# A change to a kernel

A Trainium2 kernel in raw Bass. Each change is traced through the code before it is run; then its result is given, and at the end why.

## The inputs

From the reference program:

~~~python
kernel_name = 'mk_lm_tower_d2_tok_ids768_r4_d96c30'
~~~

The reference program's inputs, by name, type and shape:

~~~text
x: int32 [16, 256]
L0_tok_embedding: float32 [8000, 192]
L0_tok_pos_enc: float32 [256, 192]
L0_tok_ln_g: float32 [4, 192]
L0_tok_ln_b: float32 [4, 192]
L0_tok_Win: float32 [4, 384, 192]
L0_tok_b_in: float32 [4, 384]
L0_tok_convw: float32 [4, 192, 4]
L0_tok_convb: float32 [4, 192]
L0_tok_Wd: float32 [4, 192, 192]
L0_tok_bd: float32 [4, 192]
L0_tok_WB: float32 [4, 192, 192]
L0_tok_bB: float32 [4, 192]
L0_tok_WC: float32 [4, 192, 192]
L0_tok_bC: float32 [4, 192]
L0_tok_Wout: float32 [4, 192, 192]
L0_tok_bout: float32 [4, 192]
L0_attn_Wq: float32 [192, 768]
L0_attn_Wk: float32 [192, 768]
L0_attn_Wv: float32 [192, 384]
L0_attn_Wg: float32 [192, 384]
L0_attn_Wo: float32 [384, 192]
L0_attn_gn_weight: float32 [384]
L0_attn_gn_bias: float32 [384]
L0_ffn_slots: float32 [64, 192]
L0_ffn_scale: float32 [64]
L0_ffn_fc1_weight: float32 [64, 192, 768]
L0_ffn_fc1_bias: float32 [64, 768]
L0_ffn_fc2_weight: float32 [64, 768, 192]
L0_ffn_fc2_bias: float32 [64, 192]
L0_ffn_norm_weight: float32 [192]
L1_attn_qkv_w: float32 [576, 192]
L1_attn_qkv_b: float32 [576]
L1_attn_qkv_B: float32 [576, 192]
L1_attn_proj_w: float32 [192, 192]
L1_attn_proj_b: float32 [192]
L1_attn_proj_B: float32 [192, 192]
L1_ffn_fc1_w: float32 [768, 192]
L1_ffn_fc1_b: float32 [768]
L1_ffn_fc2_w: float32 [192, 768]
L1_ffn_fc2_b: float32 [192]
L1_ffn_gate_pair: float32 [6, 2, 192]
L1_ffn_atom_in_w: float32 [5, 768, 192]
L1_ffn_atom_in_b: float32 [5, 768]
L1_ffn_atom_out_w: float32 [5, 192, 768]
L1_ffn_atom_out_b: float32 [5, 192]
L1_ffn_balance_bias: float32 [6, 2]
~~~

## The kernel

This version passes the check below. Parts that the changes do not touch are left out, as marked.

~~~python
from contextlib import ExitStack
import concourse.bass as bass
import numpy as np
from concourse import mybir
F32 = mybir.dt.float32
I32 = mybir.dt.int32
ALU = mybir.AluOpType
ACT = mybir.ActivationFunctionType
AX_X = mybir.AxisListType.X
P = 128
B, S, D = 16, 256, 192
V = 8000
L = 4
# ... lines 14 to 16 left out
GT = 4
NG = TILES // GT
GB = 2
N = GT * P
EPS = 1e-5
# ... lines 22 to 38 left out
NCLS, NATOMS = 6, 5
CT_N = NCLS * B
def build(nc, A, out, slot_out):
    ctx = ExitStack()
    with ctx:
# ... lines 44 to 47 left out
        banks = ctx.enter_context(nc.psum_tensor("banks", [P, 8, 512], F32))
# ... lines 49 to 231 left out
        s_tr = sem("transposed_in_psum")
# ... lines 233 to 247 left out
        s_res = sem("residual_updated")
# ... lines 249 to 263 left out
        s_rres = sem("retention_residual_updated")
# ... lines 265 to 309 left out
        s_cres = sem("mixture_residual_updated")
# ... lines 311 to 313 left out
        s_jp = sem("shared_bank_filled")
# ... lines 315 to 327 left out
        s_fw = sem("ffn_weights_loaded")
        s_atom = sem("atom_weights_loaded")
        s_clsg = sem("class_rows_gathered")
# ... lines 331 to 348 left out
        def wait(eng, s_, v):
            if not isinstance(v, int) or v > 0:
                eng.wait_ge(s_, v)
        def ln_stats(dve, q, t0, mul=1.0, add=EPS):
            for i in range(GT):
                dve.bn_stats(st[:, i, :], X[:, t0 + i, :]).then_inc(s_stat, 1)
            dve.wait_ge(s_stat, q * (2 * GT) + GT)
            dve.memset(wait_slot[:, :], 0.0)
            for i in range(GT):
                dve.bn_aggr(mv[:, i, :], st[:, i, :]).then_inc(s_stat, 1)
            dve.wait_ge(s_stat, q * (2 * GT) + 2 * GT)
            dve.tensor_scalar(vare[:, :], mv[:, :, 1], mul, add, ALU.mult, ALU.add).then_inc(s_var, 1)
        def ln_rstd(pool, q):
            pool.wait_ge(s_var, q + 1)
            pool.tensor_tensor(rstd[:, :], vare[:, :], mhalf[:, 0:GT], ALU.pow).then_inc(s_rstd, 1)
        def ln_apply(dve, q, t0, free=None):
            dve.wait_ge(s_rstd, q + 1)
            dve.wait_ge(*(free or (s_tr, q * 2)))
            for i in range(GT):
                dve.tensor_scalar(xn[:, i, :], X[:, t0 + i, :], mv[:, i, 0:1], rstd[:, i:i + 1],
                                  ALU.subtract, ALU.mult).then_inc(s_xn, 1)
        def transpose_group(pe, q, tq=None):
            pe.wait_ge(s_xn, (q + 1) * GT)
            pe.wait_ge(s_hT, (q if tq is None else tq) * 2)
            for k in range(2):
                for i in range(GT):
                    ins = pe.transpose(banks[0:HD, k, i * P:(i + 1) * P], xn[:, i, k * HD:(k + 1) * HD], ident[:, :])
                ins.then_inc(s_tr, 1)
# ... lines 377 to 381 left out
        NT = L * NG
        def run_tok(eng, body):
            for j in range(-2, NG - 2):
                body(j, j % 2, {d for d in range(-2, 3) if 0 <= j - d < NT})
            with eng.Fori((NG - 2) // 2, (NT - 2) // 2) as i:
                for h in range(2):
                    body(2 * i + h, h, set(range(-2, 3)))
            for j in range(NT - 2, NT + 2):
                body(j, j % 2, {d for d in range(-2, 3) if 0 <= j - d < NT})
# ... lines 391 to 393 left out
        TOK_DONE = NT * GT
# ... lines 395 to 401 left out
        Q_MIX = NT + NG
        AW = 6 * 16
        Q_ATT = Q_MIX + NG
        JOBS_FIRST = 2 + 2 * QC + GT + 2
        JOBS = 2 * QC + GT + 2 + 2
        CLS_VAR, CLS_NORMS = 3, 7
        FW = 10 * 16
        ATOMS_W = 8 * 16
        Q_FFN = Q_ATT + NG
        ATOM_ROLE = [(0, slice(2 * a, 2 * a + 2)) for a in range(3)] + [(1, slice(a, NCLS, 2)) for a in range(2)]
        def classes(x, which):
            return x.rearrange("p (n b) -> p n b", n=NCLS)[:, which, :]
# ... lines 414 to 441 left out
        JOBS_TAIL = JOBS_FIRST + JOBS * (NG - 1) - 1 - 2 + 2
# ... lines 443 to 451 left out
        def more(i):
            return not isinstance(i, int) or i < NG - 1
# ... lines 454 to 467 left out
        def _(sp):
# ... lines 469 to 494 left out
            for dst, name in ((wqk, "wqk"), (wv1, "wv1"), (wp1, "wp1"), (qkb, "qkb")):
                sp.wait_ge(s_res, TOK_DONE)
# ... lines 497 to 499 left out
            sp.wait_ge(s_rres, 2 * NG)
            for dst, name in ((w1f, "w1f"), (w2f, "w2f"), (b1f, "b1f"), (atom_b1, "atom_b1"), (atom_b2, "atom_b2"),
                              (gates, "gates"), (balance, "balance")):
                sp.dma_start(dst, A[name]).then_inc(s_fw, 16)
            sp.dma_start(b2f, A["b2f"].rearrange("(o d) -> o d", o=1).broadcast_to((P, D))).then_inc(s_fw, 16)
            sp.dma_start(atom_in[RING], A["atom_in"][RING]).then_inc(s_fw, 16)
            sp.dma_start(atom_out[RING], A["atom_out"][RING]).then_inc(s_fw, 16)
# ... lines 507 to 521 left out
            sp.wait_ge(s_je, JOBS_TAIL + 1)
            for n in range(NCLS):
                sp.dma_start(cls_x[n * B:(n + 1) * B, :], X[n:n + 1, ::2, :]).then_inc(s_clsg, 16)
            rows_out = out.rearrange("(t p) d -> p t d", p=P)
            with sp.Fori(0, NG) as g:
                sp.wait_ge(s_eres, 2 * g + 2)
                for t in range(GT):
                    lo = NCLS if t % 2 == 0 else 0
# ... lines 530 to 532 left out
            for n in range(NCLS):
                sp.dma_start(out.rearrange("(b t) d -> t b d", b=B)[n], fin[1][n * B:(n + 1) * B, :]).then_inc(s_out, 16)
            sp.wait_ge(s_out, 16 * (TILES + NCLS))
        @block.gpsimd
        def _(pool):
# ... lines 538 to 554 left out
                                            ).then_inc(s_gath[g], 16)
            gather(0)
            gather(1)
            pool.wait_ge(s_sl, 1)
            pool.tensor_tensor(sln2[:, 1:2], sln2[:, 0:1], mhalf[0:SLOTS, 0:1], ALU.pow).then_inc(s_slr, 1)
            def step(j, par, on):
                if 2 in on:
                    pool.wait_ge(s_hc, j - 1)
                    wait(pool, s_yp, j - 2)
                    pool.tensor_tensor(hsum, hc[:, 0, :], hc[:, 1, :], ALU.add).then_inc(s_hsum, 1)
                if isinstance(j, int) and j + 4 < NG:
                    gather(j + 4)
                if -2 in on:
                    ln_rstd(pool, j + 2)
                    q = j + 2
                    pool.wait_ge(s_xn, (q + 1) * GT)
                    if isinstance(q, int) and q == 0:
                        pool.wait_ge(s_vec, 32)
# ... lines 573 to 578 stand in the diff
                    for h in range(H0):
                        for w in range(2):
                            n = 12 * g + 2 * h + w
                            pool.wait_ge(s_rot, 3 * n + 3)
                            pool.tensor_tensor(qk[w][h % 2], qk[w][h % 2], swp[w], ALU.add).then_inc(s_radd, 1)
                        if h == 1 and prev:
                            pool.wait_ge(s_gn, GN_STEPS * (g - 1) + GN_VAR)
                            pool.tensor_tensor(grs, gvar, mhalf[:, 0:2 * NCH], ALU.pow).then_inc(s_grs, 1)
                        if h == 4 and not (isinstance(g, int) and g == NG - 1):
                            ln_rstd(pool, NT + g + 1)
# ... lines 589 to 595 stand in the diff
                    ln_rstd(pool, Q_MIX + i)
                    pool.wait_ge(s_n2c, i + 1)
                    pool.tensor_tensor(rn, n2c, mhalf[:, 0:GT], ALU.pow).then_inc(s_rn, 1)
            run_mix(mix)(pool)
            def add_bias(g, q0, bias, done):
                pool.wait_ge(s_xn, GT * (q0 + g + 1))
                xg = X[:, bass.ds(g * GT, GT), :]
                pool.tensor_tensor(xg, xg, bias.rearrange("p (o d) -> p o d", o=1).broadcast_to((P, GT, D)),
                                   ALU.add).then_inc(done, 1)
            def separate_keys(U, u, par, keys_out):
                b, c = u // QG, u % QG
                first = c * HG % TH
                pool.wait_ge(s_je, keys_out)
                wait(pool, s_p1, HG * (U - 1))
                k = qkT[par][QC + c * HG // TH][:, b * S:(b + 1) * S]
                pool.tensor_tensor(kd[u % 2], k.rearrange("p (o s) -> p o s", o=1).broadcast_to((QT, HG, S)),
                                   own_rows[:, first:first + HG].rearrange("p (h o) -> p h o", o=1)
                                   .broadcast_to((QT, HG, S)), ALU.mult).then_inc(s_kd, 1)
            def att(g, par, base, jobs):
                for u in range(UN):
                    U = UN * g + u
                    if u + 1 < UN:
                        separate_keys(U + 1, u + 1, par, base)
                    elif (UN - 2, 0) in jobs:
                        separate_keys(U + 1, 0, 1 - par, base + jobs[UN - 2, 0][2] + 1)
                    pool.wait_ge(s_rd, U + 1)
                    pr = probs[u % 2].rearrange("p h n s -> p (h n) s")
                    pool.tensor_tensor(pr, pr, rden1[u % 2].rearrange("p (a o) -> p a o", o=1).broadcast_to((P, HG * 2, S)),
                                       ALU.mult).then_inc(s_pn, 1)
                    if u == 2 and (UN - 1, 1) in jobs:
# ... lines 626 to 642 stand in the diff
                pool.tensor_tensor(crs[:, sl], cpw[:, sl], mhalf[0:CT_N, sl], ALU.pow).then_inc(s_crs, 1)
            with pool.Fori(2, NG) as g:
                ln_rstd(pool, Q_FFN + g)
                add_bias(g, Q_FFN, b2f, s_b2f)
        @block.vector
        def _(dve):
            dve.wait_ge(s_idx, 16)
            dve.tensor_scalar(tok_neg[:, :], tok_i[:, :], 0.0, float(V), ALU.is_lt, ALU.mult).then_inc(s_fix, 1)
            dve.wait_ge(s_fix, 1)
            dve.tensor_tensor(tok_fix[:, :], tok_neg[:, :], tok_i[:, :], ALU.add).then_inc(s_fix, 1)
            dve.wait_ge(s_fix, 2)
            dve.tensor_scalar(tok_neg[:, :], tok_fix[:, :], float(V - 1), 0.0, ALU.min, ALU.max).then_inc(s_fix, 1)
            dve.wait_ge(s_fix, 3)
            dve.tensor_copy(tok_fix[:, :], tok_neg[:, :]).then_inc(s_fix, 1)
            for u in upad:
                dve.memset(u[:, :, :, 0:TAPS - 1], 0.0).then_inc(s_pads, 1)
            dve.wait_ge(s_vec, 32)
            dve.tensor_scalar(vec[:, :, V_NBD:V_NBD + 2], vec[:, :, V_BD:V_BD + 2], -1.0, None,
# ... lines 661 to 697 left out
            def residual_part(j):
# ... lines 699 to 703 left out
                for i in range(GT):
                    xt = X[:, bass.ds(j % NG * GT + i, 1), :].rearrange("p a d -> p (a d)")
                    dve.scalar_tensor_tensor(xt, banks[:, 2 + i // 2, (i % 2) * D:(i % 2 + 1) * D],
                                             ysum[:, i:i + 1], xt,
                                             ALU.mult, ALU.add).then_inc(s_res, 1)
            def step(j, par, on):
                if 2 in on:
                    scan_part(j - 2)
                if 1 in on:
                    conv_part(j - 1, 1 - par)
                if 2 in on:
                    residual_part(j - 2)
                if -2 in on:
                    q = j + 2
                    if isinstance(q, int) and q < NG:
                        dve.wait_ge(s_gath[q], 16 * GT)
                        for b in range(GB):
                            xb = X[:, q * GT + 2 * b:q * GT + 2 * b + 2, :]
                            dve.tensor_tensor(xb, xb, pos[:, :, :], ALU.add).then_inc(s_emb, 1)
                        dve.wait_ge(s_emb, (q + 1) * GB)
                    else:
# ... lines 725 to 730 stand in the diff
                head = H0 * g + h
                dst = qk[w][h % 2]
                ps = banks[:, 2 + w, :]
                dve.wait_ge(s_qkp, n + 1)
                if not isinstance(g, int) or head >= 2:
                    dve.wait_ge(s_sp, 2 * (head - 1))
                if not isinstance(g, int) or n >= 2:
                    dve.wait_ge(s_radd, n - 1)
                def v(x):
                    return x.rearrange("p (b t) -> p b t", b=GB)
                def tab(x):
                    return x.rearrange("p (o t) -> p o t", o=1).broadcast_to((x.shape[0], GB, S))
                dve.tensor_tensor(v(dst), v(ps), tab(rot_cos[w]), ALU.mult).then_inc(s_rot, 1)
                for lo, hi in ((0, 64), (64, 0)):
                    dve.tensor_tensor(v(swp[w][lo:lo + 64, :]), v(ps[hi:hi + 64, :]), tab(rot_sin[w][hi:hi + 64, :]),
                                      ALU.mult).then_inc(s_rot, 1)
            def apply_mask(g, h):
                head = H0 * g + h
                for b in range(GB):
                    dve.wait_ge(s_sp, 2 * head + b + 1)
                    if not isinstance(g, int) or head >= 2:
# ... lines 752 to 768 left out
            def gn_var(g):
# ... lines 770 to 775 left out
                dve.scalar_tensor_tensor(gvar, gs[:, :, 1], EPS, gmsq, ALU.add, ALU.subtract).then_inc(s_gn, 1)
# ... lines 777 to 798 left out
            def ret_residual(g):
                dve.wait_ge(s_rop, g + 1)
                for i in range(2):
                    xt = X[:, bass.ds(g * GT + 2 * i, 2), :]
                    dve.tensor_tensor(xt, banks[:, i, 0:2 * D].rearrange("p (t d) -> p t d", t=2), xt,
                                      ALU.add).then_inc(s_rres, 1)
            def ret(g, cur, prev):
                for h in range(H0):
                    if cur:
                        rotary(g, h, 0)
                        rotary(g, h, 1)
                        if h >= 1:
                            apply_mask(g, h - 1)
                    if prev and h == 0:
                        gn_stats(g - 1)
                    if prev and h == 1:
                        gn_var(g - 1)
                    if prev and h == 2:
                        gn_apply(g - 1)
# ... lines 818 to 830 stand in the diff
                dve.wait_ge(s_lt, 2 * g + 1)
                dve.reduce_max(mx, banks[0:SLOTS, 2, :].rearrange("p (b t) -> p b t", b=GB), AX_X).then_inc(s_mx, 1)
                dve.wait_ge(s_mx, g + 1)
                wait(dve, s_E, 2 * g)
                dve.tensor_scalar(nmx, mx, -1.0, None, ALU.mult).then_inc(s_nmx, 1)
                dve.wait_ge(s_lt, 2 * g + 2)
                lg = banks[:, 3, 0:GT * SLOTS].rearrange("p (t s) -> p t s", t=GT)
                dve.reduce_max(cmx, lg, AX_X).then_inc(s_cmx, 1)
                dve.wait_ge(s_cmx, g + 1)
                wait(dve, s_trc, g)
                dve.tensor_tensor(Cl, lg, per_tile(cmx, SLOTS), ALU.subtract).then_inc(s_sub, 1)
            def per_tile(x, n):
                return x.rearrange("p (t o) -> p t o", o=1).broadcast_to((P, GT, n))
            def mix_stats(i):
                ln_stats(dve, Q_MIX + i, i * GT, 1.0 + EPS, EPS * EPS)
            def weighted_norm(i, par):
                q = Q_MIX + i
                dve.wait_ge(s_rstd, q + 1)
# ... lines 849 to 866 left out
            def unit_tokens(i, par):
                dve.wait_ge(s_rn, i + 1)
                dve.wait_ge(s_tr, 2 * (Q_MIX + i))
# ... lines 870 to 873 left out
                dve.reciprocal(rden, den).then_inc(s_rden, 1)
                dve.wait_ge(s_rden, g + 1)
                wait(dve, s_trY, g)
                for b in range(GB):
                    dve.tensor_scalar(yv[:, b, :], banks[0:SLOTS, 6, b * D:(b + 1) * D], rden[:, b:b + 1], None,
                                      ALU.mult).then_inc(s_yv, 1)
            def mix(i, par, cur, prev):
                if more(i):
                    mix_stats(i + 1)
                if prev:
                    combine_weights(i - 1)
                    slot_inputs(i - 1)
                if more(i):
                    weighted_norm(i + 1, 1 - par)
                    clamp_squares(i + 1)
                if cur:
                    shift_logits(i)
                if more(i):
# ... lines 892 to 898 stand in the diff
            run_mix(mix)(dve)
            def bias_fc1(n, r):
                dve.wait_ge(s_ht, n + 1)
                wait(dve, s_gl, n - 1)
                dve.tensor_tensor(hb[r % 2].rearrange("p (c b) -> p c b", c=FC),
                                  banks[:, 4 + r % 2, 0:FC * B].rearrange("p (c b) -> p c b", c=FC),
                                  b1[:, bass.ds(n, 1), :].rearrange("p o c -> p c o").broadcast_to((P, FC, B)),
                                  ALU.add).then_inc(s_hb, 1)
            def slot(n, r, k):
                if not isinstance(n, int) or n >= 1:
                    bias_fc1(n - 1, (r - 1) % RING)
                dve.wait_ge(s_fc1, n + 1)
                wait(dve, s_ht, n - 1)
                dve.tensor_copy(hraw[r % 2], banks[0:B, 2 * (r % 2):2 * (r % 2) + 2, :].rearrange("p a n -> p (a n)")
                                [:, 0:FF]).then_inc(s_hr, 1)
            run_slots(dve, slot)
            bias_fc1(SLOTS - 1, RING - 1)
            def combine(g, par, cur, prev):
                if cur:
                    wait(dve, s_co, g - 1)
# ... lines 919 to 924 stand in the diff
                        xt = X[:, bass.ds((g - 1) * GT + 2 * i, 2), :]
                        dve.tensor_tensor(xt, banks[:, 2 * (1 - par) + i, 0:2 * D].rearrange("p (t d) -> p t d", t=2), xt,
                                          ALU.add).then_inc(s_cres, 1)
            dve.wait_ge(s_y2a, 16)
            run_combine(dve, combine)
            def job_wait(n):
                dve.wait_ge(s_jp, n + 1)
            def values(par, t, n, bank=6):
                job_wait(n)
                dve.tensor_tensor(va[par][:, t, :, ::2, :],
                                  banks[:, bank, 0:D].rearrange("p (a h d) -> p a h d", h=2, d=HD1),
                                  vb1.rearrange("p (a h d) -> p a h d", h=2, d=HD1), ALU.add).then_inc(s_je, 1)
            def norm_stats(g):
                ln_stats(dve, Q_ATT + g, g * GT)
            def norm_apply(g, *free):
                ln_apply(dve, Q_ATT + g, g * GT, free)
            def att_residual(g, b, n):
                job_wait(n)
                dve.wait_ge(s_pb, g + 1)
                xt = X[:, bass.ds(g * GT + 2 * b, 2), :]
                dve.tensor_tensor(xt, banks[:, 6, 0:2 * D].rearrange("p (t d) -> p t d", t=2), xt,
                                  ALU.add).then_inc(s_je, 1)
# ... lines 947 to 950 left out
            def att(g, par, base, jobs):
                for u in range(UN):
# ... lines 953 to 956 left out
                        dve.reduce_max(smx[:, h, :], banks[:, h, :].rearrange("p (n m) -> p n m", n=2), AX_X).then_inc(s_smx, 1)
                        dve.wait_ge(s_smx, n)
                        dve.tensor_scalar(neg_max[:, 2 * h:2 * h + 2], smx[:, h, :], -1.0, None, ALU.mult).then_inc(s_neg, 1)
                    def job(k):
                        if (u, k) in jobs:
                            kind, item, n = jobs[u, k]
                            if kind == "v":
                                values(1 - par, item, base + n)
                            elif kind == "proj":
                                att_residual(g - item, item, base + n)
                    if u or not isinstance(g, int) or g:
                        keep_transposed(U - 1, (u - 1) % 2)
                    job(0)
                    dve.wait_ge(s_ex, 2 * HG * (U + 1))
                    dve.reciprocal(rden1[u % 2], den1[u % 2]).then_inc(s_rd, 1)
                    job(1)
                    if u == 2 and (UN - 1, 1) in jobs:
# ... lines 974 to 984 stand in the diff
            norm_apply(1, s_jp, 2)
            dve.wait_ge(s_da, 2)
            for t in range(GT):
# ... lines 988 to 994 stand in the diff
                    ln_apply(dve, Q_FFN, 0, (s_jp, JOBS_TAIL))
                else:
                    ln_apply(dve, Q_FFN + g, g * GT, (s_tr, 2 * (Q_ATT + g)))
            cls_n_done = [0]
            def cls_link(ins):
                cls_n_done[0] += 1
                ins.then_inc(s_cls, 1)
                dve.wait_ge(s_cls, cls_n_done[0])
            def over(x, n):
                return x.rearrange("p (s o) -> p s o", o=1).broadcast_to((CT_N, x.shape[1], n))
            def class_norm():
                dve.wait_ge(s_clsg, 16 * NCLS)
                cls_link(dve.bn_stats(cst, cls_x))
                cls_link(dve.bn_aggr(cmv, cst))
                cls_link(dve.tensor_scalar(cpw[:, 0:1], cmv[:, 1:2], EPS, None, ALU.add))
                assert cls_n_done[0] == CLS_VAR
                dve.wait_ge(s_crs, 1)
# ... lines 1012 to 1032 left out
            def class_out():
                for a in range(NATOMS):
                    role, which = ATOM_ROLE[a]
                    w = len(range(NCLS)[which]) * B
# ... lines 1037 to 1040 left out
                                          atom_b2[:, a, k:k + 1], None, ALU.add).then_inc(s_cand, 1)
                for r in range(2):
                    dve.wait_ge(s_candT, 1)
                    wait(dve, s_fin, r)
                    dve.scalar_tensor_tensor(fin[r], banks[0:CT_N, 7, r * D:(r + 1) * D], pick[:, r:r + 1],
                                             fin[0] if r else cls_x, ALU.mult, ALU.add).then_inc(s_fin, 1)
            def ffn(g, par, cur, prev):
                if cur and not (isinstance(g, int) and g == NG - 1):
                    ffn_norm(g + 1)
                if prev:
                    dve.wait_ge(s_f2, g)
                    dve.wait_ge(s_b2f, g)
                    for i in range(2):
                        xt = X[:, bass.ds((g - 1) * GT + 2 * i, 2), :]
                        dve.tensor_tensor(xt, banks[:, 6 + i, 0:2 * D].rearrange("p (t d) -> p t d", t=2), xt,
                                          ALU.add).then_inc(s_eres, 1)
                if isinstance(g, int) and g == 0:
                    class_norm()
# ... lines 1059 to 1066 stand in the diff
        def _(act):
            act.wait_ge(s_sw, 32)
            act.activation(slT_junk[:, :], slots, ACT.Square, accum_out=sln2[:, 0:1]).then_inc(s_slq, 1)
            act.wait_ge(s_slp, 1)
            act.activation(slT[:, :, :], banks[0:HD, 0, 0:2 * SLOTS].rearrange("p (k s) -> p k s", k=2),
                           ACT.Identity).then_inc(s_slT, 1)
            act.wait_ge(s_nbd, 1)
            act.wait_ge(s_pads, 2)
            def col(lay, c):
                return vec[:, bass.ds(lay, 1), c:c + 1].rearrange("p a b -> p (a b)")
            def step(j, par, on):
                if 0 in on:
                    if not isinstance(j, int) or j >= 2:
                        act.wait_ge(s_conv, 8 * (j - 1))
                    for k in range(2):
                        act.wait_ge(s_uvp, 4 * j + k + 1)
                        act.activation(upad[par][:, k, :, TAPS - 1:],
                                       banks[0:HD, 4 + k, :].rearrange("p (b t) -> p b t", b=GB),
                                       ACT.Identity, bias=col(j // NG, V_BU + k), scale=1.0).then_inc(s_uve, 1)
                    if not isinstance(j, int) or j >= 2:
# ... lines 1087 to 1091 left out
                if -1 in on:
                    q = j + 1
                    act.wait_ge(s_uvp, 4 * q)
                    for k in range(2):
                        act.wait_ge(s_tr, 2 * q + k + 1)
# ... lines 1097 to 1108 left out
            def plain_hT(q, free, value):
                act.wait_ge(free, value)
                for k in range(2):
                    act.wait_ge(s_tr, 2 * q + k + 1)
                    act.activation(hT[:, k, :], banks[0:HD, k, :], ACT.Identity).then_inc(s_hT, 1)
            def ret(g, cur, prev):
                if not cur:
# ... lines 1116 to 1127 left out
                if not (isinstance(g, int) and g == NG - 1):
                    plain_hT(NT + g + 1, s_qkp, 12 * (g + 1))
                act.wait_ge(s_pv, H0 * g + 6)
                act.activation(oT[:, 2, :], banks[:, 5, :], ACT.Identity).then_inc(s_oT, 1)
            plain_hT(NT, s_uvp, 4 * NT)
            act.wait_ge(s_res, TOK_DONE)
# ... lines 1134 to 1140 left out
            def mix(i, par, cur, prev):
# ... lines 1142 to 1158 left out
                if cur:
                    if isinstance(i, int) and i == 0:
                        plain_hT(Q_MIX, s_qkp, 12 * NG)
                    else:
                        plain_hT(Q_MIX + i, s_lt, 2 * i)
# ... lines 1164 to 1171 left out
            act.wait_ge(s_rres, 2 * NG)
# ... lines 1173 to 1190 left out
            def slot(n, r, k):
                copy_input(n, r)
                if not (isinstance(n, int) and n == 0):
# ... lines 1194 to 1197 left out
            def combine(g, par, cur, prev):
                if cur:
# ... lines 1200 to 1202 left out
            def half_hT(k, n):
                act.wait_ge(s_jp, n + 1)
                act.activation(hT[:, k, :], banks[0:HD, 6, :], ACT.Identity).then_inc(s_je, 1)
            def qk_out(par, i, n, bank=6):
                w, c = i % 2, i // 2
                act.wait_ge(s_jp, n + 1)
# ... lines 1209 to 1217 left out
                        act.activation(probs[par][:, h, n, :], banks[:, h, n * S:(n + 1) * S], ACT.Exp,
                                       bias=neg_max[:, 2 * h + n:2 * h + n + 1], scale=1.0,
                                       accum_out=den1[par][:, 2 * h + n:2 * h + n + 1]).then_inc(s_ex, 1)
            def keep_output(n_b, used):
                act.wait_ge(s_av, QG * (n_b + 1))
                act.wait_ge(s_jp, used)
                act.activation(aoT, banks[0:HD, 7, :].rearrange("p (k n) -> p k n", k=2), ACT.Identity).then_inc(s_ao, 1)
            def att(g, par, base, jobs):
                for u in range(UN):
                    exps(UN * g + u, u % 2)
                    for k in range(2):
                        if (u, k) in jobs:
                            kind, item, n = jobs[u, k]
                            if kind == "qk":
                                qk_out(1 - par, item, base + n)
                            elif kind == "hT":
                                half_hT(item, base + n)
                    if u == 1 and not (isinstance(g, int) and g == 0):
# ... lines 1236 to 1245 stand in the diff
                half_hT(k, JOBS_FIRST - 2 + k)
            run_attention(act, att)
            keep_output(GB * NG - 1, JOBS_TAIL)
            def ffn(g, par, cur, prev):
                if cur:
                    wait(act, s_f2, g - 1)
                    for c in range(FC):
                        act.wait_ge(s_f1, FC * g + c + 1)
                        act.activation(hid[par][:, c, :], banks[:, 2 + (FC * par + c) % 4, :], ACT.Gelu,
                                       bias=b1f[:, c:c + 1], scale=1.0).then_inc(s_gf, 1)
                    if not (isinstance(g, int) and g == NG - 1):
                        plain_hT(Q_ATT + g + 1, s_f1, FC * (g + 1))
                if isinstance(g, int) and g == 0:
                    act.wait_ge(s_cls, CLS_VAR + 1)
                    act.activation(csq[:, 0, :], cls_n, ACT.Square, accum_out=cpw[:, 1:2]).then_inc(s_csq, 1)
                    for r in range(2):
                        act.activation(csq[:, 1 + r, :], gates[:, r, :], ACT.Square,
                                       accum_out=cpw[:, 2 + r:3 + r]).then_inc(s_csq, 1)
                    act.wait_ge(s_clT, 1)
                    act.activation(cls_T, banks[0:HD, 6, 0:2 * CT_N].rearrange("p (k n) -> p k n", k=2),
                                   ACT.Identity).then_inc(s_clTe, 1)
                    for a in range(NATOMS):
                        role, which = ATOM_ROLE[a]
                        w = len(range(NCLS)[which]) * B
                        act.wait_ge(s_ain, a + 1)
                        for c in range(FC):
                            act.activation(classes(cls_h[role][:, c, :], which),
                                           banks[:, 7 - a % 2, c * w:(c + 1) * w].rearrange("p (n b) -> p n b", b=B),
                                           ACT.Gelu, bias=atom_b1[:, a, c:c + 1], scale=1.0).then_inc(s_ag, 1)
                    act.wait_ge(s_cls, CLS_NORMS + 5)
                    act.activation(prob, lg1, ACT.Exp).then_inc(s_cexp2, 1)
            act.wait_ge(s_je, JOBS_TAIL + 1)
            act.wait_ge(s_fw, FW)
            plain_hT(Q_ATT, s_jp, JOBS_TAIL)
            run_mix(ffn)(act)
        @block.tensor
        def _(pe):
            pe.wait_ge(s_const, 6)
            pe.wait_ge(s_sl, 2)
            for k in range(2):
                ins = pe.transpose(banks[0:HD, 0, k * SLOTS:(k + 1) * SLOTS], slots[:, k * HD:(k + 1) * HD],
                                   ident[0:SLOTS, 0:SLOTS])
            ins.then_inc(s_slp, 1)
            pe.wait_ge(s_slT, 1)
            def two_halves(o, w, x):
                pe.matmul(o, w(0), x(0), start=True, stop=False)
                return pe.matmul(o, w(1), x(1), start=False, stop=True)
            def wo_part(j, par):
                pe.wait_ge(s_wout, (j // NG + 1) * 16)
                pe.wait_ge(s_uve, 4 * j + 4)
                pe.wait_ge(s_res, GT * j)
                for i in range(GT):
                    ins = two_halves(banks[:, 2 + i // 2, (i % 2) * D:(i % 2 + 1) * D],
                                     lambda k: sv[par][:, k, i * P:(i + 1) * P], lambda k: wout[:, k, :])
                ins.then_inc(s_wop, 1)
# ... lines 1301 to 1307 left out
            def uv_part(j):
                pe.wait_ge(s_win, (j // NG + 1) * 16)
                pe.wait_ge(s_hT, 2 * j + 2)
                for c in range(4):
                    if not isinstance(j, int) or j >= 2:
# ... lines 1313 to 1354 left out
            def qk_item(g, h, w):
                n = 12 * g + 2 * h + w
                if not isinstance(g, int) or n >= 2:
# ... lines 1358 to 1360 left out
            def scores(g, h):
# ... lines 1362 to 1364 left out
                for b in range(GB):
                    if not isinstance(g, int) or head >= 1:
# ... lines 1367 to 1384 left out
            def gn_sums(g):
                pe.wait_ge(s_gn, GN_STEPS * g + 14)
                pe.wait_ge(s_hT, 2 * (NT + g + 1) if not isinstance(g, int) or g < NG - 1 else 2 * (NT + NG))
# ... lines 1388 to 1396 left out
            def ret(g, cur, prev):
                if cur:
                    pe.wait_ge(s_hT, 2 * (NT + g) + 2)
                for h in range(H0):
                    if cur:
# ... lines 1402 to 1405 left out
                                vg(g, GT + h - 3)
                            qk_item(g, h, w)
                    if prev and h == 1:
                        gn_sums(g - 1)
                    if cur and h >= 2:
                        pv(g, h - 2)
                    if cur and h >= 1:
                        scores(g, h - 1)
                if prev:
                    ret_out(g - 1)
                if cur:
                    pv(g, H0 - 2)
                    scores(g, H0 - 1)
                    if not (isinstance(g, int) and g == NG - 1):
                        pe.wait_ge(s_rres, 2 * g)
                        transpose_group(pe, NT + g + 1)
                    pv(g, H0 - 1)
            pe.wait_ge(s_rw, RET_W)
            pe.wait_ge(s_ysum, NT)
            transpose_group(pe, NT)
            run_groups(pe, ret)
            def mix(i, par, cur, prev):
                g = i - 1
                if prev:
                    pe.wait_ge(s_E, 2 * g + 2)
                    wait(pe, s_eT, g)
                    for t in range(GT):
                        ins = flip(pe, banks[:, 4, t * SLOTS:(t + 1) * SLOTS], E_[:, t * P:(t + 1) * P],
                                   ident[0:SLOTS, 0:SLOTS], t == 0)
                    ins.then_inc(s_tre, 1)
                    pe.wait_ge(s_cn, g + 1)
                    wait(pe, s_CT, g)
                    for t in range(GT):
                        ins = flip(pe, banks[0:SLOTS, 5, t * P:(t + 1) * P], Cl[:, t, :], ident[:, :], t == 0)
                    ins.then_inc(s_trc, 1)
                    pe.wait_ge(s_eT, g + 1)
                    wait(pe, s_yv, 2 * g)
                    for b in range(GB):
                        ins = two_halves(banks[0:SLOTS, 6, b * D:(b + 1) * D], lambda k: eT[:, 2 * b + k, :],
                                         lambda k: xw[1 - par][:, 2 * b + k, :])
                    ins.then_inc(s_y, 1)
                if cur:
                    pe.wait_ge(s_tokn, GT * (i + 1))
                    pe.wait_ge(s_hT, 2 * (Q_MIX + i))
                    for k in range(2):
# ... lines 1451 to 1453 left out
                        ins.then_inc(s_tr, 1)
                    pe.wait_ge(s_hT, 2 * (Q_MIX + i) + 2)
# ... lines 1456 to 1471 left out
            pe.wait_ge(s_rres, 2 * NG)
# ... lines 1473 to 1496 left out
            def slot(n, r, k):
                if isinstance(n, int) and n == 0:
# ... lines 1499 to 1508 left out
            def combine(g, par, cur, prev):
                if cur:
                    pe.wait_ge(s_y2, g + 1)
                    pe.wait_ge(s_cp, g + 1)
                    wait(pe, s_cres, 2 * (g - 1))
# ... lines 1514 to 1518 left out
            def task(n):
                lax = isinstance(n, int) and 2 < n < JOBS_FIRST - 2 and n != 2 + 2 * QC
                wait(pe, s_je, n - lax)
            def half_transpose(q, k, n):
# ... lines 1523 to 1526 left out
                ins.then_inc(s_jp, 1)
            def qk_in(i, n, bank=6):
                task(n)
                m = ((i % 2) * QC + i // 2) * QT
                two_halves(banks[0:QT, bank, :], lambda k: wqk[:, k, m:m + QT], lambda k: hT[:, k, :]).then_inc(s_jp, 1)
            def v_in(t, n, bank=6):
                task(n)
                two_halves(banks[:, bank, 0:D], lambda k: hT[:, k, t * P:(t + 1) * P],
                           lambda k: wv1[:, k, :]).then_inc(s_jp, 1)
            def project(n_b, n):
# ... lines 1537 to 1541 left out
                ins.then_inc(s_jp, 1)
            def scores(U, u, par):
# ... lines 1544 to 1546 left out
                for h in range(HG):
                    if not isinstance(U, int) or U:
# ... lines 1549 to 1562 left out
            def values_out(U, u, par):
                b, c = u // QG, u % QG
                pe.wait_ge(s_pe, U + 1)
                if c == 0:
                    wait(pe, s_ao, U // QG if isinstance(U, int) else (U - u) // QG + b)
# ... lines 1568 to 1577 left out
            def run_job(g, base, job):
                kind, item, n = job
                n = base + n
                if kind == "qk":
                    qk_in(item, n)
                elif kind == "v":
                    v_in(item, n)
                elif kind == "proj":
                    project(GB * g - 1 if item else GB * g, n)
                elif kind == "hT":
                    half_transpose(Q_ATT + g + 2, item, n)
            def att(g, par, base, jobs):
                for u in range(UN):
                    U = UN * g + u
                    scores(U, u, par)
                    if u or not isinstance(g, int) or g:
                        transpose_probs(U - 1, (u - 1) % 2)
                    if (u, 0) in jobs:
                        run_job(g, base, jobs[u, 0])
                    if u >= 2 or not isinstance(g, int) or g:
                        values_out(U - 2, (u - 2) % UN, par if u >= 2 else 1 - par)
# ... lines 1599 to 1605 stand in the diff
                qk_in(i, 2 + i, turn(2 + i))
            for t in range(GT):
                v_in(t, 2 + 2 * QC + t, turn(2 + 2 * QC + t))
            for k in range(2):
                half_transpose(Q_ATT + 1, k, JOBS_FIRST - 2 + k)
            run_attention(pe, att)
            last = UN * NG
            transpose_probs(last - 1, 1)
            values_out(last - 2, UN - 2, 1)
            values_out(last - 1, UN - 1, 1)
            project(GB * NG - 1, JOBS_TAIL)
            def ffn(g, par, cur, prev):
                if cur:
                    pe.wait_ge(s_hT, 2 * (Q_ATT + g) + 2)
                    for c in range(FC):
                        wait(pe, s_gf, FC * g + c - 3)
                        two_halves(banks[:, 2 + (FC * par + c) % 4, :], lambda k: w1f[:, k, c * P:(c + 1) * P],
                                   lambda k: hT[:, k, :]).then_inc(s_f1, 1)
                    if not (isinstance(g, int) and g == NG - 1):
                        transpose_group(pe, Q_FFN + g + 1, Q_ATT + g + 1)
                if prev:
                    pe.wait_ge(s_gf, FC * g)
                    wait(pe, s_eres, 2 * (g - 1))
                    if isinstance(g, int) and g == 1:
                        pe.wait_ge(s_ag, FC * NATOMS)
                    if isinstance(g, int) and g == NG:
# ... lines 1632 to 1638 left out
                if isinstance(g, int) and g == 0:
                    class_in()
                if isinstance(g, int) and g == NG - 1:
                    class_candidates()
            def class_in():
# ... lines 1644 to 1650 left out
                for a in range(NATOMS):
                    which = ATOM_ROLE[a][1]
                    w = len(range(NCLS)[which]) * B
# ... lines 1654 to 1658 left out
                    ins.then_inc(s_ain, 1)
            def class_candidates():
                pe.wait_ge(s_ag, FC * NATOMS)
                pe.wait_ge(s_eres, 2 * (NG - 1))
                for a in range(NATOMS):
                    role, which = ATOM_ROLE[a]
                    w = len(range(NCLS)[which]) * B
                    wait(pe, s_cand, 2 * (a - 1))
                    for k in range(2):
                        for c in range(FC):
                            ins = pe.matmul(banks[0:HD, 6 + a % 2, k * w:(k + 1) * w].rearrange("p (n b) -> p n b", b=B),
                                            atom_out[a][:, c, k * HD:(k + 1) * HD],
                                            classes(cls_h[1 - role][:, c, :], which), start=c == 0, stop=c == FC - 1)
                    ins.then_inc(s_aout, 1)
                pe.wait_ge(s_cand, 2 * NATOMS)
                for r in range(2):
                    for k in range(2):
# ... lines 1676 to 1684 stand in the diff
    return np.ascontiguousarray(np.moveaxis(w.reshape(*w.shape[:-2], 2, HD, w.shape[-1]), -3, -2))
def columns(v):
    v = np.asarray(v)
    return np.moveaxis(v.reshape(*v.shape[:-1], -1, HD), -1, 0)
def rows(w, n):
    return w.reshape(-1, n, w.shape[1]).transpose(1, 0, 2)
def retention_tables():
    f = np.float32
    half = DQK // 2
    t = np.arange(S, dtype=f)
    angles = t[:, None] * (f(1) / f(10000) ** (np.arange(half, dtype=f) / f(half)))[None, :]
    zeta = (np.arange(half, dtype=f) + f(half)) / f(DQK)
    tables = {}
    for name, sign in (("q", f(1)), ("k", f(-1))):
        decay = zeta[None, :] ** (sign * t[:, None] / f(512))
        cos, sin = (np.cos(angles) * decay).T, (np.sin(angles) * decay).T
        tables["cos_" + name] = np.concatenate([cos, cos])
# ... lines 1702 to 1728 left out
    data.update(rq=rows(r["Wq"], HD), rk=rows(r["Wk"], HD), rv=rows(r["Wv"], HD), rg=rows(r["Wg"], HD),
                ro=rows(r["Wo"], P), gnw=r["gn_weight"].reshape(NCH, P).T, gnb=r["gn_bias"].reshape(NCH, P).T,
                **retention_tables())
    f = {k[len("L0_ffn_"):]: v for k, v in a.items() if k.startswith("L0_ffn_")}
    data.update(slots=f["slots"], slot_scale=f["scale"][:, None], normw=f["norm_weight"], b2=f["fc2_bias"],
                b1=f["fc1_bias"].reshape(SLOTS, FC, P).transpose(2, 0, 1),
                fc1=f["fc1_weight"].reshape(SLOTS, 2, HD, FF).transpose(0, 2, 1, 3),
                fc2=f["fc2_weight"].reshape(SLOTS, FC, P, D).transpose(0, 2, 1, 3))
# ... lines 1737 to 1739 left out
    data.update(wqk=halves(np.concatenate([wq, wk])), wv1=halves(wv), wp1=halves(m["proj_w"]),
                qkb=np.concatenate([bq, bk]).reshape(2 * QC, QT).T, vb1=bv, pb1=m["proj_b"])
    e = {k[len("L1_ffn_"):]: v for k, v in a.items() if k.startswith("L1_ffn_")}
    data.update(w1f=halves(e["fc1_w"]), w2f=rows(e["fc2_w"].T, P), b1f=e["fc1_b"].reshape(FC, P).T, b2f=e["fc2_b"],
                atom_in=halves(e["atom_in_w"]),
                atom_out=e["atom_out_w"].transpose(0, 2, 1).reshape(NATOMS, FC, P, D).transpose(0, 2, 1, 3),
                atom_b1=e["atom_in_b"].reshape(NATOMS, FC, P).transpose(2, 0, 1),
                atom_b2=e["atom_out_b"].reshape(NATOMS, 2, HD).transpose(2, 0, 1),
                gates=np.repeat(e["gate_pair"], B, axis=0), balance=np.repeat(e["balance_bias"], B, axis=0))
# ... lines 1749 to 1757 left out
~~~

## The check

Each version is built for the chip and then run in the instruction-level simulator with its race detector on. The run must end, and the outputs must be finite and agree with the reference within bounds. A version can fail by a data race, a semaphore race, a deadlock, NaN or inf, wrong values, a read of memory that it has not written, or a refusal by the build. The simulator fills memory that was never written with NaN and refuses most reads of bytes that still belong to an earlier tile. The race detector takes semaphore waits and drains, with what follows from them, as order. Queue order serves between TensorE's matmuls and transposes, except in the row-tile case below; on another engine it does not order a compute instruction's write after an earlier compute instruction's read, whatever the distance. It also counts as data races, when nothing orders them, two engines on one PSUM bank and 32-partition quadrant, reads included; two matmuls from different row tiles of one tiling mode into one bank and quadrant; and two Pool instructions in which different Q7 cores both read or both write the same 16 partitions, the cores being counted from each operand's start partition. A wait on an engine's compute instruction covers its earlier compute instructions. Most reads of SBUF or PSUM bytes last written under another tensor's name are refused, padding included.

## Change 1, to the kernel above

~~~diff
--- before.py
+++ after.py
@@ -573,6 +573,8 @@
                     xg = X[:, bass.ds(q % NG * GT, GT), :]
                     bb = boutb[:, bass.ds(q // NG, 1), :].broadcast_to((P, GT, D))
                     pool.tensor_tensor(xg, xg, bb, ALU.add).then_inc(s_bout, 1)
+                if isinstance(j, int) and j + 2 == NT:
+                    ln_rstd(pool, NT)
             run_tok(pool, step)
             def ret(g, cur, prev):
                 if cur:
@@ -589,7 +591,6 @@
                 else:
                     pool.wait_ge(s_gn, GN_STEPS * (g - 1) + GN_VAR)
                     pool.tensor_tensor(grs, gvar, mhalf[:, 0:2 * NCH], ALU.pow).then_inc(s_grs, 1)
-            ln_rstd(pool, NT)
             run_groups(pool, ret)
             def mix(i, par, cur, prev):
                 if cur:
@@ -626,17 +627,17 @@
                         ln_rstd(pool, Q_ATT + g + 2)
                     if u == 4 and (UN - 1, 1) in jobs:
                         add_bias(g + 2, Q_ATT, pb1, s_pb)
-            pool.wait_ge(s_cres, 2 * NG)
             pool.wait_ge(s_aw, AW)
             for g in range(2):
                 ln_rstd(pool, Q_ATT + g)
                 add_bias(g, Q_ATT, pb1, s_pb)
             separate_keys(0, 0, 0, 2 + 2 * QC)
             run_attention(pool, att)
-            pool.wait_ge(s_fw, FW)
-            pool.wait_ge(s_clsg, 16 * NCLS)
             for g in range(2):
                 ln_rstd(pool, Q_FFN + g)
+                if g == 0:
+                    pool.wait_ge(s_fw, FW)
+                    pool.wait_ge(s_clsg, 16 * NCLS)
                 add_bias(g, Q_FFN, b2f, s_b2f)
             for n, sl in enumerate((slice(0, 1), slice(1, 4))):
                 pool.wait_ge(s_cls, (CLS_VAR, CLS_NORMS)[n])
@@ -725,6 +726,10 @@
                         dve.wait_ge(s_res, (q - NG + 1) * GT)
                     ln_stats(dve, q, q % NG * GT)
                     ln_apply(dve, q, q % NG * GT)
+                if isinstance(j, int) and j + 2 == NT:
+                    dve.wait_ge(s_res, (NT - NG + 1) * GT)
+                    ln_stats(dve, NT, 0)
+                    ln_apply(dve, NT, 0)
             run_tok(dve, step)
             def rotary(g, h, w):
                 n = 12 * g + 2 * h + w
@@ -818,13 +823,14 @@
                     if cur and h == 4 and not (isinstance(g, int) and g == NG - 1):
                         ln_stats(dve, NT + g + 1, (g + 1) * GT)
                         ln_apply(dve, NT + g + 1, (g + 1) * GT)
+                if not cur:
+                    dve.wait_ge(s_rres, 2)
+                    ln_stats(dve, Q_MIX, 0, 1.0 + EPS, EPS * EPS)
                 if prev:
                     ret_residual(g - 1)
                 if cur:
                     apply_mask(g, H0 - 1)
             dve.wait_ge(s_res, TOK_DONE)
-            ln_stats(dve, NT, 0)
-            ln_apply(dve, NT, 0)
             dve.wait_ge(s_rw, RET_W)
             run_groups(dve, ret)
             def shift_logits(g):
@@ -892,7 +898,6 @@
                     unit_tokens(i + 1, 1 - par)
             dve.wait_ge(s_rres, 2 * NG)
             dve.wait_ge(s_cw, CW)
-            mix_stats(0)
             weighted_norm(0, 0)
             clamp_squares(0)
             unit_tokens(0, 0)
@@ -919,6 +924,9 @@
                     dve.tensor_tensor(y2[par], y2all[:, bass.ds(g * GB, GB), :],
                                       b2.rearrange("p (o d) -> p o d", o=1).broadcast_to((SLOTS, GB, D)),
                                       ALU.add).then_inc(s_y2, 1)
+                if not cur:
+                    dve.wait_ge(s_cres, 2)
+                    ln_stats(dve, Q_ATT, 0)
                 if prev:
                     dve.wait_ge(s_co, g)
                     for i in range(2):
@@ -974,11 +982,10 @@
                         norm_stats(g + 2)
                     if u == 4 and (UN - 1, 1) in jobs:
                         norm_apply(g + 2, s_jp, base)
+            norm_apply(0, s_tr, 2 * Q_ATT)
             dve.wait_ge(s_cres, 2 * NG)
             for v in va:
                 dve.memset(v[:, :, :, 1, :], 0.0).then_inc(s_da, 1)
-            norm_stats(0)
-            norm_apply(0, s_tr, 2 * Q_ATT)
             dve.wait_ge(s_aw, AW)
             dve.tensor_scalar(qkb[:, 0:QC], qkb[:, 0:QC], HD1 ** -0.5, None, ALU.mult).then_inc(s_qb, 1)
             norm_stats(1)
@@ -988,7 +995,6 @@
                 values(0, t, 2 + 2 * QC + t, turn(2 + 2 * QC + t))
             run_attention(dve, att)
             keep_transposed(UN * NG - 1, 1)
-            att_residual(NG - 1, 1, JOBS_TAIL)
             def ffn_norm(g):
                 ln_stats(dve, Q_FFN + g, g * GT)
                 if isinstance(g, int) and g == 0:
@@ -1059,8 +1065,9 @@
                     class_route()
                 if isinstance(g, int) and g == NG - 1:
                     class_out()
+            ffn_norm(0)
+            att_residual(NG - 1, 1, JOBS_TAIL)
             dve.wait_ge(s_je, JOBS_TAIL + 1)
-            ffn_norm(0)
             dve.wait_ge(s_fw, FW)
             run_mix(ffn)(dve)
         @block.scalar
@@ -1236,10 +1243,10 @@
                         keep_output(GB * g - 1, base)
                     if u == 5:
                         keep_output(GB * g, base + (jobs[3, 1][2] + 1 if (3, 1) in jobs else 0))
+            for k in range(2):
+                half_hT(k, k)
             act.wait_ge(s_cres, 2 * NG)
             act.wait_ge(s_qb, 1)
-            for k in range(2):
-                half_hT(k, k)
             for i in range(2 * QC):
                 qk_out(0, i, 2 + i, turn(2 + i))
             for k in range(2):
@@ -1599,7 +1606,6 @@
                     if (u, 1) in jobs:
                         run_job(g, base, jobs[u, 1])
             pe.wait_ge(s_aw, AW)
-            pe.wait_ge(s_cres, 2 * NG)
             for k in range(2):
                 half_transpose(Q_ATT, k, k)
             for i in range(2 * QC):
@@ -1676,9 +1682,9 @@
                         ins = pe.transpose(banks[0:CT_N, 7, r * D + k * HD:r * D + (k + 1) * HD], cand[r][:, k, :],
                                            ident[0:HD, 0:HD])
                 ins.then_inc(s_candT, 1)
+            transpose_group(pe, Q_FFN, Q_ATT)
             pe.wait_ge(s_je, JOBS_TAIL + 1)
             pe.wait_ge(s_fw, FW)
-            transpose_group(pe, Q_FFN, Q_ATT)
             run_mix(ffn)(pe)
 def halves(w):
     w = np.swapaxes(np.asarray(w), -1, -2)
~~~

### Trace

1. Hunks in order.
- Pool `step`: `ln_rstd(pool, NT)` moves to the step with `j + 2 == NT` (vare, rstd, s_var, s_rstd), and its call before `run_groups` goes.
- Pool, attention head: the wait on s_cres goes.
- Pool, FFN head: the s_fw and s_clsg waits move behind the first `ln_rstd`.
- DVE `step`: stats and apply of NT at `j + 2 == NT` (X group 0, st, mv, xn), and the later pair goes.
- DVE `ret`, `not cur`: stats of Q_MIX, and `mix_stats(0)` goes.
- DVE `combine`, `not cur`: stats of Q_ATT. `norm_apply(0, ...)` moves ahead of the s_cres wait.
- DVE tail: `ffn_norm(0)` moves ahead of the last `att_residual`.
- ACT: two `half_hT` calls move ahead of the s_cres and s_qb waits.
- PE: the s_cres wait goes before `half_transpose`. `transpose_group(pe, Q_FFN, Q_ATT)` moves ahead of the s_je and s_fw waits.

2. Token phase. With S=256 and B=16 there are 32 tiles of 128 rows, so NG=8 and NT=32. `run_tok` reaches j=30 in its last Python loop, where j is an int, so the branch is taken exactly once; the Fori covers 6..29. At j=30, `0 <= j + 2 < NT` is false, so -2 is not in `on` and no second stats call collides. Does X group 0 hold its final value? The last-layer group 0 is q=24, and its residual brings s_res to 100. The wait is `(NT - NG + 1) * GT` = 100, and `residual_part(28)` has already been issued, so the count is reachable. Pool's bias for group 0 belongs to q=24 too; the lines at the head of `residual_part` are left out, but residual 24 is the final update of those rows.

3. Can NT's apply deadlock? `ln_apply` waits s_rstd >= 33 and s_tr >= 64. Pool issues `ln_rstd(32)` in its own j=30 step, after `hsum` for 28, which needs s_hc >= 29, and DVE's `scan_part(28)` precedes the new lines. The s_tr wait names group 31, whose xn DVE wrote at j=29. An ordinary q waits for group q-1 in the same manner, so the pipeline distance is the usual one. PE's transpose of NT follows later, after s_ysum. No cycle appears.

4. Scratch reuse at every moved stats call. `bn_stats` rewrites st after the old `bn_aggr` reads; `ln_stats` of the previous q waited `q * (2 * GT) + 2 * GT`, so those reads are finished. `bn_aggr` rewrites mv after older applies read it; the wait on the new `bn_stats` covers earlier DVE instructions. vare is rewritten after Pool read it, and the previous apply waited on s_rstd. Pool rewrites rstd only after s_var, which is behind the same waits. The q values stay consecutive: 31, NT, ..., Q_MIX-1, Q_MIX, ..., Q_ATT, so the s_stat thresholds keep their meaning.

5. `ret` with `not cur`. This is the closing call, g=8. `dve.wait_ge(s_rres, 2)` is met by `ret_residual(0)`, issued at g=1. The stats read rows 0..3 of X, while `ret_residual(7)` writes rows 28..31. Pool gives Q_MIX's rstd in its `mix`, and `weighted_norm(0, 0)` waits `s_rstd, q + 1`. The arguments `1.0 + EPS, EPS * EPS` equal those of `mix_stats`. The values agree.

6. `combine` with `not cur`. s_cres >= 2 comes from group 0's residual at g=1; the last residual writes rows 28..31. Then `norm_apply(0, s_tr, 2 * Q_ATT)` writes xn; the earlier PE transposes that read xn are counted by s_tr. Pool no longer waits on s_cres: does `add_bias(0)` hit live data? It waits `s_xn >= GT * (Q_ATT + 1)`, which follows all DVE reads of group 0, and it writes rows 0..3 only. `add_bias(1)` waits for the apply of group 1, which DVE issues after `dve.wait_ge(s_cres, 2 * NG)`. pb1 is still guarded by s_aw.

7. PE and ACT without the s_cres wait. `half_hT` reads bank 6, while combine's residual reads banks 0 to 3, so bank 6 does not meet it. hT is rewritten after s_jp, which follows all earlier PE matmuls. The body of `half_transpose` is left out, so its s_xn wait is not seen, though the former s_cres wait could not have ordered xn for it either: the old `norm_apply(0)` came after s_cres.

8. Next question: `qk_in(0, 2, turn(2))` waits s_je >= 2, and `qk_in(1, 3, ...)` with lax also waits 2; both can now run before the last residual has finished. At n=4, s_je >= 3 needs `qk_out`, which ACT issues behind s_cres. So only two banks, turn(2) and turn(3), are exposed. The last residual (g=8, taking par 0) reads banks 2 and 3. Does the apply already cover it? s_je >= 2 needs both `half_hT`, which need s_jp from the transposes of xn. DVE issues the last residual before `norm_apply(0)`, and a wait on an apply's increment covers the earlier DVE instructions. Hence, granted the transposes wait for xn, the residual is already finished, whatever `turn` returns. The suspicion ends there.

9. The s_qb wait stays ahead of ACT's `qk_out`. No cycle: DVE's apply needs Pool's rstd, Pool needs s_aw from DMA, and those loads are issued on SP behind earlier phases; line 497 to 499 are left out, but DVE has issued every combine residual by then.

10. Attention tail. `ffn_norm(0)` reads X group 0, last written by `att_residual` for group 0 during g=0 or g=1. DVE later waits on its own s_smx increments in every unit up to g=7, which covers those writes. `ln_apply` waits `(s_jp, JOBS_TAIL)`: all jobs up to JOBS_TAIL-1, the last readers of xn, and not the final projection. Pool now gives rstd before s_clsg. Had it not, s_clsg would need s_je = JOBS_TAIL+1, which the later `att_residual` supplies, a cycle; the moved waits avoid it. `add_bias(0)` still waits for s_clsg, so the class rows are gathered before b2f is added.

11. The early PE `transpose_group(Q_FFN)` writes banks 0 and 1, once the score banks. ACT's `exps` read them: DVE waited `s_ex, 2 * HG * (U + 1)` for the last unit before its apply, and PE waits s_xn, so that read is ordered. DVE's `reduce_max` and `keep_transposed` precede the apply on DVE and are covered. The pending `att_residual` reads bank 6 and ACT's `keep_output` bank 7, different banks. s_hT >= 2*Q_ATT is already met. ACT's `plain_hT(Q_ATT)` waits s_tr and keeps its s_je wait.

12. Weighing: nothing found fails on the printed lines. The riskiest new access is PE's early write of banks 0 and 1 against ACT's last exponentials; `dve.wait_ge(s_ex, 2 * HG * (U + 1))` followed by s_xn closes it. Second is `qk_in` beside the last combine residual, closed through s_xn. Residual doubt lies in left-out bodies and possible buffer aliasing. The forecast is a pass.

Verdict before the run: it passes the check (chance of passing: 86 in 100).

### Result

The version failed with a data race.

~~~text
PsumBankConflict: PSUM bank conflict (core 0): PE WRITE(banks) and the earlier DVE READ(banks) both use PSUM bank 2, partitions 0-31, and nothing orders them: the earlier instruction is DVE instruction #1029 and engine PE is only synchronized with DVE instructions through #1027.
Prior Instruction I-2119 : DVE TensorScalarPtr out=[dt.float32@X_set+5568:[[6144, 128], [1, 192]]] in=[dt.float32@banks_set+1216:[[4096, 128], [1, 192]], dt.float32@arena_set+11801:[[16384, 128], [1, 1]], dt.float32@X_set+5568:[[6144, 128], [1, 192]]] op0=AluOpType.mult reverse0=False op1=AluOpType.add reverse1=False apply_transpose=False is_tensor_scalar_addr=False is_scalar_tensor_tensor=True is_tensor_tensor_scan=False negate_second_output=False  update:S[residual_updated]++1
Current Instruction I-7807 :  PE Matmult out=[dt.float32@banks_set+1024:[[4096, 128], [1, 512]]] in=[dt.float32@hT_set:[[1024, 96], [1, 512]], dt.float32@w_arena_set+3200:[[12960, 96], [1, 128]]] start_tensor_calc=True stop_tensor_calc=False tile_size=(128, 128) tile_position=(0, 0) 
~~~

## Trying a fix

The earlier access is DVE #1029, the `residual_part` instruction for `i = 1`: it reads bank 2 from column 192 and updates X tile 5568 / 192 = 29, so group 7, hence j=31. PE, synchronized through #1027, writes all of bank 2 from hT: by its shape and bank likely `qk_item(0, 0, 0)` of retention. Formerly DVE ran `ln_apply(dve, NT, 0)` after `dve.wait_ge(s_res, TOK_DONE)`, so PE's s_xn wait covered every residual. The change moved that apply to j=30, ahead of residuals 29 to 31; `s_ysum` does not count residuals. PE needs `s_res >= TOK_DONE` before retention writes banks 2 and 3. Placed after `transpose_group(pe, NT)`, the wait leaves the early transposes alone. Combine's last residual still precedes its apply, and the tail keeps its s_je wait.

~~~diff
--- before.py
+++ after.py
@@ -1431,4 +1431,5 @@
             pe.wait_ge(s_ysum, NT)
             transpose_group(pe, NT)
+            pe.wait_ge(s_res, TOK_DONE)
             run_groups(pe, ret)
             def mix(i, par, cur, prev):
~~~

The last residual supplies the count TOK_DONE = 128, and the wait covers all earlier DVE reads of banks 2 and 3. PE has already issued every token matmul, so no cycle arises. Transposes touch banks 0 and 1 only. What remains is a second fault that the first hid, in the early attention transposes or the reordered tail, whose bodies are partly left out; the printed waits appear to close both. Chance of passing: 84 in 100.

The patched version passed the check.

The pass confirms that `s_res >= TOK_DONE` ahead of `run_groups(pe, ret)` supplies the missing order. It cures the fault and keeps every moved line, though the patched version was not run on a chip. It also orders any retention work of PE outside banks 2 and 3 behind the last token residuals; how much of that could come earlier is not seen, since those bodies are left out. For banks 2 and 3, a narrower place would be `qk_item` for n = 0 and 1. That `qk_item(0, 0, 0)` is the writer remains likely, its body being left out.

## Why change 1 failed

Rule, from the check and the Trainium skill's PSUM page: two engines on one bank and quadrant need an order, reads included. Before the change it came indirectly: DVE's wait for `TOK_DONE`, then xn, the transposes and hT. On a chip the order is equally missing: an overlap raises `PSUM_COLLISION` with wrong reads, and an early matmul overwrites the unread product. No chip run shows how often.

The trace in hindsight. The sentences of step 3 hold, but the step stopped short. It closed the moved apply with "PE's transpose of NT follows later, after s_ysum. No cycle appears", which answers deadlock only. Step 2 asked whether the branch runs once, whether X group 0 was final and whether the count could be reached. Step 1 listed X, st, mv and xn for this move, but no bank. None of them asked what the old place behind `dve.wait_ge(s_res, TOK_DONE)` gave to PE.

The printed code gave the warning: `residual_part` reads `banks[:, 2 + i // 2, ...]`, `rotary` reads query and key products from `banks[:, 2 + w, :]`, and the printed guard of `qk_item` begins at n=2. PE's own wait in `wo_part` stops at 124 of 128.

Step 8 asked this very question at the mixture-to-attention seam, where DVE really does issue the last residual before `norm_apply(0)`. Step 12 therefore ranked as riskiest two places at which the patched version needed no further wait.

To carry over. When a normalisation is moved ahead of residual updates at a phase seam, check whether its xn was the only thing ordering the next phase's first matmuls after those residuals' PSUM reads, above all where the bank guard skips the first trips.
